# A change to a kernel

A Trainium2 kernel in Tile for eight cores. Each change is traced through the code before it is run; then its result is given, and at the end why.

## The inputs

From the reference program:

~~~python
kernel_name = 'mk_prb_d1_jaxref_r8_8d8976'
~~~

The reference program's inputs, by name, type and shape, before any split over the cores:

~~~text
L0_attn_x: bfloat16 [16, 256, 128]
L0_attn_Wq: bfloat16 [1024, 128]
L0_attn_Wk: bfloat16 [1024, 128]
L0_attn_Wv: bfloat16 [1024, 128]
L0_attn_Wa: bfloat16 [1024, 128]
L0_attn_ba: bfloat16 [1024]
L0_attn_Wb: bfloat16 [16, 128]
L0_attn_bb: bfloat16 [16]
L0_attn_Wg: bfloat16 [16, 128]
L0_attn_bg: bfloat16 [16]
L0_attn_WaR: bfloat16 [1024, 128]
L0_attn_baR: bfloat16 [1024]
L0_attn_Wo: bfloat16 [128, 1024]
L0_attn_ln_w: bfloat16 [128]
L0_attn_ln_b: bfloat16 [128]
L0_ffn_w1_w: bfloat16 [512, 128]
L0_ffn_w1_s: bfloat16 [512]
L0_ffn_w2_w: bfloat16 [512, 128]
L0_ffn_w2_s: bfloat16 [512]
L0_ffn_h1_w: bfloat16 [512, 512]
L0_ffn_h1_s: bfloat16 [512]
L0_ffn_h2_w: bfloat16 [512, 512]
L0_ffn_h2_s: bfloat16 [512]
L0_ffn_w3_w: bfloat16 [128, 512]
L0_ffn_w3_s: bfloat16 [128]
~~~

## The kernel

This version passes the check below.

~~~python
import numpy as np
import ml_dtypes
from contextlib import ExitStack
from concourse import mybir
ACT = mybir.ActivationFunctionType
ALU = mybir.AluOpType
BF = mybir.dt.bfloat16
F32 = mybir.dt.float32
LA_MAX = 220.0
def input_shard_spec():
    return {"L0_attn_x": (("core_a", "core_b", "hbm"), None, None)}
def _consts():
    i = np.arange(128)
    blk = i // 32
    same = (blk[:, None] == blk[None, :])
    tri = same * ((i[:, None] <= i[None, :]).astype(np.float32) - (i[:, None] % 32 <= 15).astype(np.float32))
    mid = ((blk[:, None] == np.arange(4)[None, :]) & (i[:, None] % 32 <= 15)).astype(np.float32)
    mid = np.concatenate([mid, np.zeros((128, 4), np.float32)], 1)
    s = (i % 32)[:, None]
    t = np.arange(32)[None, :]
    d = -(s < t).astype(np.float32)
    p = (s < t).astype(np.float32)
    q = (s <= t).astype(np.float32)
    i32 = (s == t).astype(np.float32)
    seln = np.zeros((128, 8, 32), np.float32)
    selb = np.zeros((128, 8, 128), np.float32)
    for hp in range(8):
        for par in range(2):
            seln[64 * par:64 * par + 64, hp, 2 * hp + par] = 1.0
            for ty in range(3):
                selb[32 * ty + 2 * hp + par, hp, 64 * par:64 * par + 64] = (-0.5, -1.0, -1.0)[ty]
    par = (blk[:, None] % 2 == np.arange(2)[None, :]).astype(np.float32)
    parts = [("par", par), ("ident", np.eye(128, dtype=np.float32)), ("trin", -tri), ("tria", tri), ("mid", mid),
             ("m96", np.concatenate([d, p, q], 1)), ("m64", np.concatenate([d, q], 1)), ("i32", i32),
             ("seln", seln.reshape(128, -1)), ("selb", selb.reshape(128, -1))]
    off, o = {}, 0
    for n, a in parts:
        off[n] = (o, o + a.shape[1])
        o += a.shape[1]
    return np.concatenate([a for _, a in parts], 1), off
def kernel(tc, ins, outs):
    nc = tc.nc
    V, S, G, T = nc.vector, nc.scalar, nc.gpsimd, nc.tensor
    I = {k[3:]: v for k, v in ins.items()}
    out = outs[0]
    with ExitStack() as es:
        c1 = es.enter_context(tc.sbuf_pool(name="c1", bufs=1))
        w2 = es.enter_context(tc.sbuf_pool(name="w2", bufs=2))
        wc = es.enter_context(tc.sbuf_pool(name="wc", bufs=2))
        pg = es.enter_context(tc.psum_pool(name="pg", bufs=8))
        def ps(dt=F32):
            return pg.tile([128, 512 if dt == F32 else 1024], dt, name="ps", tag="ps")
        def mm(o, l, r, start=True, stop=True):
            return T.matmul(o, l, r, start=start, stop=stop, skip_group_check=True)
        def act(o, i, f, **kw):
            return S.activation(o, i, f, **kw)
        def cp(eng, o, i):
            if eng is S:
                S.copy(o, i)
            else:
                V.tensor_copy(out=o, in_=i)
        def tt(o, a, b, op, eng=V):
            eng.tensor_tensor(out=o, in0=a, in1=b, op=op)
        S.preload_act_table_set("natural_log_exp_and_others")
        xt = c1.tile([128, 4, 128], BF, name="xt")
        for hf in range(2):
            nc.sync.dma_start(out=xt[:, 2 * hf:2 * hf + 2, :], in_=I["attn_x"][:, hf * 128:(hf + 1) * 128, :].rearrange("b t d -> t b d"))
        carr, off = _consts()
        ct = nc.inline_tensor(carr.astype(ml_dtypes.bfloat16), name="kconsts")
        cst = c1.tile([128, carr.shape[1]], BF, name="cst")
        nsm = off["trin"][0]
        nc.sync.dma_start(out=cst[:, :nsm], in_=ct[:, :nsm])
        wn = {}
        def wload(n, tg, j, eng):
            if (tg, "t") not in wn:
                wn[tg, "t"] = w2.tile([128, 2, 8, 128], BF, name="n" + tg, tag=tg, bufs=1)
            eng.dma_start(out=wn[tg, "t"][:, j], in_=I["attn_" + n][:, :].rearrange("(r p) d -> p r d", p=128))
            wn[n] = wn[tg, "t"][:, j]
        wload("Wk", "kb", 0, nc.sync)
        wload("Wa", "qb", 0, nc.sync)
        nc.sync.dma_start(out=cst[:, nsm:], in_=ct[:, nsm:])
        barow = c1.tile([128, 1024], BF, name="barow")
        ones = c1.tile([128, 2, 128], BF, name="ones")
        bgb = c1.tile([128, 1], BF, name="bgb")
        bgn = c1.tile([32, 128], BF, name="bgn")
        V.memset(bgb[:], 0.0)
        V.memset(ones[:], 0.0)
        V.memset(ones[0:1, 0, :], 1.0)
        V.memset(ones[32:33, 1, :], 1.0)
        V.memset(barow[:], 0.0)
        lnwb = c1.tile([128, 2], BF, name="lnwb")
        G.dma_start(out=lnwb[:, 0:1], in_=I["attn_ln_w"][:].rearrange("(p o) -> p o", o=1))
        G.dma_start(out=lnwb[:, 1:2], in_=I["attn_ln_b"][:].rearrange("(p o) -> p o", o=1))
        G.dma_start(out=barow[0:1, :], in_=I["attn_ba"][:].rearrange("(o p) -> o p", o=1))
        G.dma_start(out=bgb[32:48, :], in_=I["attn_bb"][:].rearrange("(p o) -> p o", o=1))
        G.dma_start(out=bgb[64:80, :], in_=I["attn_bg"][:].rearrange("(p o) -> p o", o=1))
        G.dma_start(out=bgn[0:16, :], in_=I["attn_Wb"][:, :])
        G.dma_start(out=bgn[16:32, :], in_=I["attn_Wg"][:, :])
        G.dma_start(out=barow[32:33, :], in_=I["attn_baR"][:].rearrange("(o p) -> o p", o=1))
        wload("WaR", "qb", 1, G)
        wload("Wq", "kb", 1, G)
        wload("Wv", "tmp", 0, G)
        G.dma_start(out=wn["tmp", "t"][:, 1], in_=I["attn_Wo"][:, :].rearrange("p (r d) -> p r d", r=8))
        wn["Wo"] = wn["tmp", "t"][:, 1]
        def C(n):
            return cst[:, off[n][0]:off[n][1]]
        ident, trin, tria = C("ident"), C("trin"), C("tria")
        midm = C("mid")[:, 0:4]
        m96, m64, i32 = C("m96"), C("m64"), C("i32")
        seln = C("seln").rearrange("p (h m) -> p h m", h=8)
        def bc(m, n):
            return m.unsqueeze(1).to_broadcast([128, n, m.shape[1]])
        epst = c1.tile([128, 1], F32, name="epst")
        V.memset(epst[:], 1e-5)
        st = c1.tile([128, 4, 6], F32, name="st")
        mv = c1.tile([128, 4, 2], F32, name="mv")
        for k in range(4):
            V.bn_stats(out=st[:, k, :], in_=xt[:, k, :])
            V.bn_aggr(out=mv[:, k, :], in_=st[:, k, :])
        rs = c1.tile([128, 4, 4], F32, name="rs")
        act(rs[:, :, 0], mv[:, :, 1], ACT.Ln, bias=epst[:])
        act(rs[:, :, 0], rs[:, :, 0], ACT.Exp, scale=-0.5)
        tt(rs[:, :, 1], rs[:, :, 0], rs[:, :, 0], ALU.mult)
        tt(rs[:, :, 1], rs[:, :, 1], mv[:, :, 1], ALU.mult)
        act(rs[:, :, 2], rs[:, :, 1], ACT.Ln, bias=epst[:])
        act(rs[:, :, 2], rs[:, :, 2], ACT.Exp, scale=-0.5)
        tt(rs[:, :, 3], rs[:, :, 2], rs[:, :, 0], ALU.mult)
        xn2 = c1.tile([128, 4, 128], BF, name="xn2")
        for k in range(4):
            V.tensor_scalar(out=xn2[:, k, :], in0=xt[:, k, :], scalar1=mv[:, k, 0:1], scalar2=rs[:, k, 3:4], op0=ALU.subtract, op1=ALU.mult)
        lnf = c1.tile([128, 2], F32, name="lnf")
        V.tensor_copy(out=lnf[:], in_=lnwb[:])
        xn2T = c1.tile([128, 512], BF, name="xn2T")
        p_ = ps(BF)
        for k in range(4):
            T.transpose(p_[:, k * 128:(k + 1) * 128], xn2[:, k, :], ident)
        V.tensor_scalar(out=xn2T[:], in0=p_[:, 0:512], scalar1=lnf[:, 0:1], scalar2=lnf[:, 1:2], op0=ALU.mult, op1=ALU.add)
        Fh = c1.tile([96, 4, 256], BF, name="Fh")
        G.memset(Fh[:], 0.0)
        nbg = c1.tile([128, 1], F32, name="nbg")
        lnbias = c1.tile([128, 1], F32, name="lnbias")
        V.memset(lnbias[0:32, :], 0.0)
        V.memset(lnbias[32:64, :], 1.0)
        V.memset(lnbias[64:128, :], 1.0)
        bgT = c1.tile([128, 2, 32], BF, name="bgT")
        V.memset(bgT[:], 0.0)
        def trans(dst, blocks, eng):
            p_ = ps(BF)
            for i, bl in enumerate(blocks):
                T.transpose(p_[:, i * 128:(i + 1) * 128], bl, ident)
            cp(eng, dst, p_[:, 0:128 * len(blocks)])
        WT = {}
        def wtrans(n, eng):
            WT[n] = c1.tile([128, 1024], BF, name="T" + n)
            trans(WT[n][:], [wn[n][:, r, :] for r in range(8)], eng)
        wtrans("Wk", S)
        wtrans("Wa", V)
        par = c1.tile([128, 2], F32, name="par")
        V.tensor_copy(out=par[:], in_=C("par"))
        wtrans("WaR", S)
        p_ = ps(BF)
        T.transpose(p_[:, 0:32], bgn[:], ident[0:32, 0:32])
        V.tensor_copy(out=bgT[:, :, 0:16], in_=p_[:, 0:32].rearrange("p (t h) -> p t h", t=2))
        G.tensor_scalar(out=nbg[:], in0=bgb[:], scalar1=-1.0, scalar2=None, op0=ALU.mult)
        Vt, Us, Ur, Ss, Sr, oT = {}, {}, {}, {}, {}, {}
        fsc = c1.tile([128, 2, 8, 2, 8], F32, name="fsc")
        H = [dict(), dict()]
        def alloc(hf):
            d = H[hf]
            d["KPQ"] = w2.tile([128, 8, 8, 96], BF, name="KPQ", tag="KPQ")
            d["KQR"] = w2.tile([128, 8, 8, 64], BF, name="KQR", tag="KQR")
            d["KnT"] = [w2.tile([128, 8, 4, 64], BF, name=f"KnT{s}", tag=f"KnT{s}") for s in range(2)]
            d["Gpq"] = w2.tile([128, 32, 96], BF, name="Gpq", tag="Gpq")
            d["Gqr"] = w2.tile([128, 32, 64], BF, name="Gqr", tag="Gqr")
            d["MT"] = [w2.tile([128, 32, 64], BF, name=f"MT{s}", tag=f"MT{s}") for s in range(2)]
        def phaseA(hf):
            d = H[hf]
            alloc(hf)
            n0 = hf * 256
            xs = xn2T[:, n0:n0 + 256]
            kb = w2.tile([128, 8, 256], BF, name="kb", tag="kb", bufs=1)
            qb = w2.tile([128, 8, 256], BF, name="qb", tag="qb", bufs=1)
            sp = w2.tile([128, 2, 2, 1024], BF, name="sp", tag="sp", bufs=1)
            def proj(dst, W, eng):
                for h2 in range(4):
                    p_ = ps()
                    for j in range(2):
                        mm(p_[:, j * 256:(j + 1) * 256], WT[W][:, (2 * h2 + j) * 128:(2 * h2 + j + 1) * 128], xs)
                    cp(eng, dst[:, 2 * h2:2 * h2 + 2, :], p_[:].rearrange("p (j n) -> p j n", j=2))
                    yield
            def alpha(si, W):
                for b in range(2):
                    ea = sp[:, si, b, :]
                    for j in range(2):
                        p_ = ps()
                        mm(p_[:], ones[:, si, :], barow[:, j * 512:(j + 1) * 512], start=True, stop=False)
                        mm(p_[:], xn2T[:, n0 + b * 128:n0 + (b + 1) * 128], WT[W][:, j * 512:(j + 1) * 512], start=False, stop=True)
                        act(sp[:, si, b, j * 512:(j + 1) * 512], p_[:], ACT.Exp, scale=-1.0)
                        yield
                    V.tensor_scalar(out=ea, in0=ea, scalar1=LA_MAX, scalar2=None, op0=ALU.min)
                    act(ea, ea, ACT.Ln, bias=1.0)
            yield from proj(kb, "Wk", V)
            yield from alpha(0, "Wa")
            k2 = w2.tile([128, 8, 256], BF, name="k2", tag="tmp", bufs=1)
            tt(k2[:], kb[:], kb[:], ALU.mult)
            p_ = ps()
            mm(p_[32:64, 0:256], bgT[:, 0, :], xs)
            mm(p_[64:96, 0:256], bgT[:, 1, :], xs)
            for hp in range(8):
                mm(p_[0:32, 0:256], seln[:, hp, :], k2[:, hp, :], start=hp == 0, stop=hp == 7)
            E = w2.tile([96, 256], F32, name="E", tag="E", bufs=1)
            act(E[32:64, :], p_[32:64, 0:256], ACT.Exp, scale=-1.0, bias=nbg[32:64, :])
            act(E[64:96, :], p_[64:96, 0:256], ACT.Exp, scale=-1.0, bias=nbg[64:96, :])
            V.tensor_scalar(out=E[0:32, :], in0=p_[0:32, 0:256], scalar1=1e-24, scalar2=None, op0=ALU.max)
            V.tensor_scalar(out=E[:], in0=E[:], scalar1=1e30, scalar2=None, op0=ALU.min)
            F = w2.tile([96, 256], F32, name="F", tag="F", bufs=1)
            act(F[:], E[:], ACT.Ln, bias=lnbias[0:96, :])
            for ty in range(3):
                r3 = slice(32 * ty, 32 * ty + 32)
                V.tensor_copy(out=Fh[r3, ty, :], in_=F[r3, :])
            tt(Fh[0:32, 3, :], F[0:32, :], Fh[0:32, 0, :], ALU.subtract)
            yield
            if hf == 0:
                wtrans("Wq", V)
                wtrans("Wv", V)
                wtrans("Wo", S)
                yield
            yield from alpha(1, "WaR")
            rnb = w2.tile([128, 8, 256], BF, name="rnb", tag="tmp", bufs=1)
            def sb(hp):
                return C("selb")[0:96, hp * 128:(hp + 1) * 128]
            for h2 in range(4):
                p_ = ps()
                for j in range(2):
                    mm(p_[:, j * 256:(j + 1) * 256], sb(2 * h2 + j), Fh[:, 0, :], start=True, stop=False)
                    mm(p_[:, j * 256:(j + 1) * 256], sb(2 * h2 + j), Fh[:, 3, :], start=False, stop=True)
                act(rnb[:, 2 * h2:2 * h2 + 2, :], p_[:].rearrange("p (j n) -> p j n", j=2), ACT.Exp)
                yield
            kh = kb
            tt(kh[:], kb[:], rnb[:], ALU.mult)
            yield from proj(qb, "Wq", S)
            AA = w2.tile([128, 2, 8, 8, 34], BF, name="AA", tag="AA", bufs=1)
            Ai = w2.tile([128, 2, 2, 8, 128], BF, name="Ai", tag="Ai", bufs=1)
            d["Kn"] = Kn = [Ai[:, s] for s in range(2)]
            KPQ, KQR = d["KPQ"], d["KQR"]
            pm = ps()
            pmv = pm[:, 0:128].rearrange("p (s h j) -> p s h j", s=2, h=8)
            for si in range(2):
                for hp in range(8):
                    for b in range(2):
                        mm(pmv[:, si, hp, b * 4:(b + 1) * 4], sp[:, si, b, hp * 128:(hp + 1) * 128], midm)
            RN = w2.tile([128, 2, 8, 2, 4], F32, name="RN", tag="RN")
            d["RN"] = RN
            act(AA[:, :, :, :, 1], pmv, ACT.Exp)
            act(RN[:].rearrange("p s h b c -> p s h (b c)"), pmv, ACT.Exp, scale=-1.0)
            yield
            kx = [None, None]
            for g in range(2):
                hs = slice(4 * g, 4 * g + 4)
                for hp in range(4 * g, 4 * g + 4):
                    pd = ps()
                    pdv = pd[:].rearrange("p (s n) -> p s n", s=2)
                    for si in range(2):
                        for b in range(2):
                            mm(pdv[:, si, b * 128:(b + 1) * 128], sp[:, si, b, hp * 128:(hp + 1) * 128], trin)
                    act(AA[:, :, hp, :, 2:34], pdv.rearrange("p s (j t) -> p s j t", j=8), ACT.Exp)
                    yield
                    pn = ps()
                    pnv = pn[:].rearrange("p (s n) -> p s n", s=2)
                    for si in range(2):
                        mm(pnv[:, si, :], sb(hp), Fh[:, 1 + si, :], start=si == 0, stop=False)
                    for si in range(2):
                        for b in range(2):
                            mm(pnv[:, si, b * 128:(b + 1) * 128], sp[:, si, b, hp * 128:(hp + 1) * 128], tria, start=False, stop=True)
                    act(Ai[:, :, :, hp, :], pnv.rearrange("p s (b n) -> p s b n", b=2), ACT.Exp)
                    yield
                khv = kh[:, hs, :].rearrange("p h (j t) -> p h j t", j=8)
                qv = qb[:, hs, :].rearrange("p h (j t) -> p h j t", j=8)
                def av(si, o):
                    return AA[:, si, hs, :, o:o + 32]
                tt(KPQ[:, hs, :, 0:32], khv, av(0, 2), ALU.mult)
                for si in range(2):
                    for b in range(2):
                        tt(Kn[si][:, b, hs], kh[:, hs, b * 128:(b + 1) * 128], Kn[si][:, b, hs], ALU.mult)
                    if si == 0:
                        tt(KQR[:, hs, :, 0:32], khv, av(1, 2), ALU.mult)
                tt(KPQ[:, hs, :, 32:64], khv, av(0, 1), ALU.mult, G)
                tt(KPQ[:, hs, :, 64:96], qv, av(0, 2), ALU.mult, V if g or hf == 0 else G)
                tt(KQR[:, hs, :, 32:64], qv, av(1, 2), ALU.mult, V if g == 0 or hf == 0 else G)
                d["ready", g] = True
                yield
            fv = fsc[:, :, :, :, 4 * hf:4 * hf + 4]
            for si in range(2):
                A33 = AA[:, si].rearrange("p h (b c) x -> p h b c x", b=2)
                tt(fv[:, si, :, :, 0:3], A33[:, :, :, 0:3, 33], RN[:, si, :, :, 1:4], ALU.mult)
                if hf == 0:
                    V.tensor_copy(out=fsc[:, si, :, :, 3], in_=A33[:, :, :, 3, 33])
            Vn = w2.tile([128, 2, 2, 512], BF, name="Vn", tag="sp", bufs=1)
            wv = WT["Wv"][:].rearrange("k (h p i) -> k h p i", h=8, p=2)
            for b in range(2):
                for p in range(2):
                    p_ = ps()
                    mm(p_[:].rearrange("p (h i) -> p h i", h=8), xn2T[:, n0 + b * 128:n0 + b * 128 + 128], wv[:, :, p, :])
                    cp(V if p else S, Vn[:, b, p, :], p_[:])
                yield
            for cc in range(4):
                v_ = Vt[4 * hf + cc] = wc.tile([128, 512], BF, name="Vt", tag="Vt", bufs=5)
                for p in range(2):
                    for b in range(2):
                        y = 2 * b + p
                        nc.sync.dma_start(out=v_[32 * y:32 * y + 32, :], in_=Vn[32 * cc:32 * cc + 32, b, p, :])
            for si in range(2):
                kx = w2.tile([128, 2, 8, 128], BF, name="kx", tag="tmp", bufs=1)
                kt = d["KnT"][si]
                for b in range(2):
                    trans(kx[:, b].rearrange("p h n -> p (h n)"), [Kn[si][:, b, hp, :] for hp in range(8)], S)
                    for cc in range(4):
                        for p in range(2):
                            y = 2 * b + p
                            nc.sync.dma_start(out=kt[32 * y:32 * y + 32, :, cc, :], in_=kx[32 * cc:32 * cc + 32, b, :, 64 * p:64 * p + 64])
                    yield
        YP = [(2 * b + p, p, b) for p in range(2) for b in range(2)]
        def inv(hf, si, g):
            d = H[hf]
            us = range(16 * g, 16 * g + 16)
            gs = slice(16 * g, 16 * g + 16)
            kn = d["Kn"][si]
            rhs = (d["KPQ"], d["KQR"])[si]
            tg = f"{si}{g}"
            gt, n, mask = ((d["Gpq"], 96, m96), (d["Gqr"], 64, m64))[si]
            G_ = gt[:, gs, :]
            per = 4 if si == 0 else 8
            PB = wc.tile([128, 16, 64], BF, name="PB", tag="PB" + tg, bufs=1)
            PM = wc.tile([128, 16, 64], BF, name="PM", tag="PM" + tg, bufs=1)
            for u0 in range(0, 16, per):
                p_ = ps()
                pv = p_[:, 0:per * n].rearrange("p (u n) -> p u n", n=n)
                for u in range(u0, u0 + per):
                    hp, cc = 4 * g + u // 4, u % 4
                    for y, p, b in YP:
                        mm(pv[32 * y:32 * y + 32, u - u0, :], kn[64 * p:64 * p + 64, b, hp, cc * 32:cc * 32 + 32],
                           rhs[64 * p:64 * p + 64, hp, b * 4 + cc, 0:n])
                tt(G_[:, u0:u0 + per, :], pv, bc(mask, per), ALU.mult)
                yield
            def pair(dst, src):
                V.tensor_scalar(out=dst[:, :, 0:32], in0=src, scalar1=par[:, 0:1], scalar2=None, op0=ALU.mult)
                act(dst[:, :, 32:64], src, ACT.Copy, scale=par[:, 1:2])
            def ptile():
                return wc.tile([128, 16, 32], BF, name="P", tag="P", bufs=2)
            def transp(src):
                P = ptile()
                V.transpose(out=P[:], in_=src)
                for i in range(2):
                    V.tensor_scalar(out=PB[:, :, 32 * i:32 * i + 32], in0=P[:], scalar1=par[:, i:i + 1], scalar2=None, op0=ALU.mult)
            PT0 = G_[:, :, 0:32]
            fl = "p u n -> p (u n)"
            transp(PT0)
            tt(PM[:, :, 32:64], PT0, bc(i32, 16), ALU.add)
            yield
            def addm(o, m):
                for b in range(2):
                    q = slice(64 * b, 64 * b + 64)
                    mm(o[q], ident[q, 64 * b:64 * b + 64], m[q], start=False)
            def sq(rhs_, n, u0=0, nu=16):
                pv = ps()[:, 0:nu * n].rearrange("p (u n) -> p u n", n=n)
                for u in range(u0, u0 + nu):
                    for b in range(2):
                        q = slice(64 * b, 64 * b + 64)
                        mm(pv[q, u - u0, :], PB[q, u, :], rhs_[q, u, :], start=u == u0, stop=False)
                return pv
            pv = sq(PT0, 32)
            cp(S, PM[:, :, 0:32], pv)
            transp(PM[:, :, 0:32])
            yield
            for k in range(3):
                for u0 in (0, 8):
                    us_ = slice(u0, u0 + 8)
                    pv = sq(PM, 64, u0, 8)
                    addm(pv[:, :, 32:64], PM[:, us_, 32:64])
                    cp(S, PM[:, us_, :], pv)
                transp(PM[:, :, 0:32])
                yield
            pv = sq(PM[:, :, 32:64], 32)
            addm(pv, PM[:, :, 32:64])
            pair(d["MT"][si][:, gs, :], pv)
            yield
        rr = {}
        def link(c, si):
            hf, cc = c // 4, c % 4
            d = H[hf]
            K = (d["KPQ"], d["KQR"])[si]
            Sh = (Ss, Sr)[si]
            Uh = (Us, Ur)[si]
            if c == 4:
                for b in range(2):
                    sv = Sh[4][b][:].rearrange("p (h i) -> p h i", h=8)
                    tt(sv, sv, d["RN"][:, si, :, b, 0].unsqueeze(2).to_broadcast([128, 8, 64]), ALU.mult)
            src = Vt[c][:] if si == 0 else rr[c][:]
            if c > 0:
                px = ps()
                for hp in range(8):
                    for y, p, b in YP:
                        mm(px[32 * y:32 * y + 32, hp * 64:(hp + 1) * 64], K[64 * p:64 * p + 64, hp, b * 4 + cc, 0:32],
                           Sh[c][b][64 * p:64 * p + 64, hp * 64:(hp + 1) * 64])
                rhs = wc.tile([128, 512], BF, name="rhs", tag=f"rhs{si}", bufs=1)
                tt(rhs[:], src, px[:], ALU.subtract)
                rh = rhs[:]
                yield
            else:
                rh = src
            pu = ps()
            U = Uh[c] = wc.tile([128, 512], BF, name=f"U{si}", tag=f"U{si}", bufs=2)
            for hp in range(8):
                for b in range(2):
                    q = slice(64 * b, 64 * b + 64)
                    mm(pu[q, hp * 64:(hp + 1) * 64], d["MT"][si][q, hp * 4 + cc, :], rh[q, hp * 64:(hp + 1) * 64])
            S.copy(U[:], pu[:])
            yield
            if c < 7:
                Sh[c + 1] = [wc.tile([128, 512], BF, name=f"S{si}{b}", tag=f"S{si}{b}", bufs=3 - si) for b in range(2)]
                for b in range(2):
                    pst = ps()
                    if c > 0:
                        mm(pst[:], ident, Sh[c][b][:], start=True, stop=False)
                    for hp in range(8):
                        for p in range(2):
                            q = slice(32 * (2 * b + p), 32 * (2 * b + p) + 32)
                            mm(pst[64 * p:64 * p + 64, hp * 64:(hp + 1) * 64],
                               d["KnT"][si][q, hp, cc, :], U[q, hp * 64:(hp + 1) * 64], start=(c == 0), stop=True)
                    tt(Sh[c + 1][b][:].rearrange("p (h i) -> p h i", h=8), pst[:].rearrange("p (h i) -> p h i", h=8),
                       fsc[:, si, :, b, c].unsqueeze(2).to_broadcast([128, 8, 64]), ALU.mult)
                yield
            if si == 0:
                pp = ps()
                if c > 0:
                    for hp in range(8):
                        for y, p, b in YP:
                            mm(pp[32 * y:32 * y + 32, hp * 64:(hp + 1) * 64], K[64 * p:64 * p + 64, hp, b * 4 + cc, 32:64],
                               Sh[c][b][64 * p:64 * p + 64, hp * 64:(hp + 1) * 64], start=hp == 0, stop=False)
                for hp in range(8):
                    for y, p, b in YP:
                        q = slice(32 * y, 32 * y + 32)
                        mm(pp[q, hp * 64:(hp + 1) * 64], d["Gpq"][q, hp * 4 + cc, 32:64], U[q, hp * 64:(hp + 1) * 64],
                           start=(c == 0), stop=True)
                r_ = rr[c] = wc.tile([128, 512], BF, name="rr", tag="rr", bufs=2)
                tt(r_[:], Vt[c][:], pp[:], ALU.subtract)
                V.tensor_scalar(out=r_[:], in0=r_[:], scalar1=1.0, scalar2=-1.0, op0=ALU.min, op1=ALU.max)
                yield
        def ochunk(c):
            hf, cc = c // 4, c % 4
            d = H[hf]
            for b in range(2):
                if cc == 0:
                    oT[hf, b] = wc.tile([128, 8, 128], BF, name="oT", tag=f"oT{b}", bufs=1)
                po = ps()
                pv = po[:, 0:256].rearrange("p (h n) -> p h n", h=8)
                if c > 0:
                    for hp in range(8):
                        for p in range(2):
                            q = slice(64 * p, 64 * p + 64)
                            mm(pv[q, hp, :], Ss[c][b][q, hp * 64:(hp + 1) * 64], d["KPQ"][q, hp, b * 4 + cc, 64:96], start=hp == 0, stop=False)
                            mm(pv[q, hp, :], Sr[c][b][q, hp * 64:(hp + 1) * 64], d["KQR"][q, hp, b * 4 + cc, 32:64], start=False, stop=False)
                for hp in range(8):
                    for p in range(2):
                        q = slice(64 * p, 64 * p + 64)
                        y = slice(32 * (2 * b + p), 32 * (2 * b + p) + 32)
                        mm(pv[q, hp, :], Us[c][y, hp * 64:(hp + 1) * 64], d["Gpq"][y, hp * 4 + cc, 64:96], start=(c == 0 and hp == 0), stop=False)
                        mm(pv[q, hp, :], Ur[c][y, hp * 64:(hp + 1) * 64], d["Gqr"][y, hp * 4 + cc, 32:64], start=False, stop=True)
                S.copy(oT[hf, b][:, :, cc * 32:(cc + 1) * 32], pv)
                yield
            if cc == 3:
                outproj(hf)
                yield
        res = c1.tile([128, 4, 128], F32, name="res")
        def ffn():
            fA = w2.tile([128, 2, 4, 512], BF, name="fA", tag="AA", bufs=1)
            fB = w2.tile([128, 3584], BF, name="fB", tag="sp", bufs=1)
            fn = {"h1": fA[:, 0], "h2": fA[:, 1], "w1": fB[:, 0:512].rearrange("p (r d) -> p r d", r=4),
                  "w2": fB[:, 512:1024].rearrange("p (r d) -> p r d", r=4)}
            nw3, w3s = fB[:, 2048:2560], fB[:, 2560:3072]
            fsb = c1.tile([128, 17], BF, name="fsb")
            for i, n in enumerate(("w1", "w2", "h1", "h2")):
                nc.sync.dma_start(out=fsb[:, 4 * i:4 * i + 4], in_=I["ffn_%s_s" % n][:].rearrange("(o p) -> p o", p=128))
            nc.sync.dma_start(out=fsb[:, 16:17], in_=I["ffn_w3_s"][:].rearrange("(p o) -> p o", o=1))
            for n in ("w1", "w2", "h1", "h2"):
                nc.sync.dma_start(out=fn[n], in_=I["ffn_%s_w" % n][:, :].rearrange("(r p) d -> p r d", p=128))
            nc.sync.dma_start(out=nw3, in_=I["ffn_w3_w"][:, :])
            ft = w2.tile([128, 4, 512], BF, name="ft", tag="KnT0")
            xn = ft[:, 0].rearrange("p (k d) -> p k d", k=4)
            xnf = w2.tile([128, 4, 128], F32, name="xnf", tag="tmp", bufs=1)
            for k in range(4):
                G.tensor_scalar(out=xnf[:, k, :], in0=xt[:, k, :], scalar1=mv[:, k, 0:1], scalar2=rs[:, k, 0:1], op0=ALU.subtract, op1=ALU.mult)
            G.tensor_copy(out=xn, in_=xnf[:])
            tt(res[:], xnf[:], xt[:], ALU.add, G)
            yield
            fs = c1.tile([128, 17], F32, name="fs")
            V.tensor_copy(out=fs[:], in_=fsb[:])
            xnT = ft[:, 1]
            trans(xnT, [xn[:, k, :] for k in range(4)], V)
            yield
            w1T = ft[:, 2]
            w2T = ft[:, 3]
            trans(w1T, [fn["w1"][:, r, :] for r in range(4)], V)
            yield
            trans(w2T, [fn["w2"][:, r, :] for r in range(4)], S)
            yield
            hT = {}
            hTt = w2.tile([128, 2, 4, 512], BF, name="hTt", tag="Ai", bufs=1)
            for i, n in enumerate(("h1", "h2")):
                hT[n] = hTt[:, i]
                for ib in range(0, 4, 2):
                    p_ = ps(BF)
                    for j in range(2):
                        for ob in range(4):
                            T.transpose(p_[:, j * 512 + ob * 128:j * 512 + (ob + 1) * 128], fn[n][:, ob, (ib + j) * 128:(ib + j + 1) * 128], ident)
                    cp(V if ib else S, hT[n][:, ib:ib + 2, :], p_[:].rearrange("p (j n) -> p j n", j=2))
                    yield
            V.tensor_scalar(out=w3s, in0=nw3, scalar1=fs[:, 16:17], scalar2=None, op0=ALU.mult)
            w3T = fB[:, 3072:3584].rearrange("p (a b) -> p a b", a=4)
            trans(fB[:, 3072:3584], [w3s[:, i * 128:(i + 1) * 128] for i in range(4)], V)
            yield
            s1 = w2.tile([128, 4, 512], BF, name="s1", tag="kb", bufs=1)
            for ob in range(4):
                pa = ps()
                mm(pa[:], w1T[:, ob * 128:(ob + 1) * 128], xnT)
                act(s1[:, ob, :], pa[:], ACT.Silu, scale=fs[:, ob:ob + 1])
                pb = ps()
                mm(pb[:], w2T[:, ob * 128:(ob + 1) * 128], xnT)
                V.scalar_tensor_tensor(out=s1[:, ob, :], in0=pb[:], scalar=fs[:, 4 + ob:5 + ob], in1=s1[:, ob, :], op0=ALU.mult, op1=ALU.mult)
                yield
            cur = s1
            for li, n in enumerate(("h1", "h2")):
                nx = w2.tile([128, 4, 512], BF, name="g" + n, tag=("qb", "tmp")[li], bufs=1)
                for ob in range(4):
                    pa = ps()
                    for ib in range(4):
                        mm(pa[:], hT[n][:, ib, ob * 128:(ob + 1) * 128], cur[:, ib, :], start=ib == 0, stop=ib == 3)
                    act(nx[:, ob, :], pa[:], ACT.Gelu, scale=fs[:, 8 + 4 * li + ob:9 + 4 * li + ob])
                    yield
                cur = nx
            pf = ps()
            for k in range(4):
                for ib in range(4):
                    mm(pf[:, k * 128:(k + 1) * 128], cur[:, ib, k * 128:(k + 1) * 128], w3T[:, ib, :], start=ib == 0, stop=ib == 3)
            tt(res[:], res[:], pf[:].rearrange("p (k d) -> p k d", k=4), ALU.add)
            yield
        att = {}
        def outproj(hf):
            WoT = WT["Wo"][:].rearrange("p (h d) -> p h d", h=8)
            pf = ps()
            for b in range(2):
                for hp in range(8):
                    mm(pf[:, b * 128:(b + 1) * 128], oT[hf, b][:, hp, :], WoT[:, hp, :], start=hp == 0, stop=hp == 7)
            if hf == 0:
                att[hf] = c1.tile([128, 256], F32, name="att")[:]
                S.copy(att[hf], pf[:, 0:256])
            else:
                att[hf] = pf[:, 0:256]
        def outphase(hf):
            mine = c1.tile([128, 2, 128], BF, name=f"mine{hf}")
            tt(mine[:], att[hf].rearrange("p (b d) -> p b d", b=2), res[:, 2 * hf:2 * hf + 2, :], ALU.add)
            every = w2.tile([128, 8, 256], BF, name=f"every{hf}", tag=("kb", "qb")[hf], bufs=1)
            with tc.collective(replica_groups=[list(range(8))], shared_outs=[every[:]], sems=1) as cc:
                (recv,) = cc.sems
                cc.remote_dma_broadcast_einops(every[:], mine[:].rearrange("p b d -> p (b d)"), remote_sem=recv, repeat="R p f -> S p R f")
                cc.wait_inc(recv, 16, acquire=[every[:]])
            nc.sync.dma_start(out=out[:, hf * 128:(hf + 1) * 128, :].rearrange("r t d -> t r d"),
                              in_=every[:].rearrange("p r (b d) -> p (r b) d", b=2))
        def rrobin(*gens):
            gens = list(gens)
            while gens:
                for g_ in list(gens):
                    try:
                        next(g_)
                    except StopIteration:
                        gens.remove(g_)
        def until(gen, cond):
            for _ in gen:
                if cond():
                    return
        def lockstep(*gens):
            gens = list(gens)
            while gens:
                for g_ in list(gens):
                    try:
                        next(g_)
                    except StopIteration:
                        gens.remove(g_)
                yield
        def links(lo, hi, rtail):
            for c in range(lo, hi):
                gl = [link(c, 0)]
                if c > 0:
                    gl.append(link(c - 1, 1))
                yield from lockstep(*gl)
                if c > 0:
                    yield from ochunk(c - 1)
            if rtail:
                yield from link(hi - 1, 1)
                yield from ochunk(hi - 1)
        def mix(*pairs):
            live = [[g_, w_, 0.0] for g_, w_ in pairs]
            while live:
                for e in list(live):
                    e[2] += e[1]
                    while e[2] >= 1:
                        e[2] -= 1
                        try:
                            next(e[0])
                        except StopIteration:
                            live.remove(e)
                            break
                yield
        def run(gen):
            for _ in gen:
                pass
        def seq(*gens):
            for g_ in gens:
                yield from g_
        a0 = phaseA(0)
        until(a0, lambda: H[0].get(("ready", 0)))
        i00, i10 = inv(0, 0, 0), inv(0, 1, 0)
        until(mix((a0, 1), (i00, 0.4), (i10, 0.4)), lambda: H[0].get(("ready", 1)))
        a1 = phaseA(1)
        inv0 = lockstep(i00, i10, inv(0, 0, 1), inv(0, 1, 1))
        until(mix((inv0, 1), (a0, 1)), lambda: a0.gi_frame is None)
        alive = lambda g_: g_.gi_frame is not None
        m = mix((inv0, 1), (a1, 2))
        until(m, lambda: not alive(inv0))
        def a1gen():
            for _ in a1:
                yield
                if H[1].get(("ready", 1)):
                    break
            yield from lockstep(a1, inv(1, 0, 0), inv(1, 1, 0), inv(1, 0, 1), inv(1, 1, 1))
        run(mix((links(0, 4, False), 1), (a1gen(), 1)))
        run(mix((links(4, 8, True), 1), (ffn(), 1)))
        outphase(0)
        outphase(1)
~~~

## The check

Each version is built for the chip and then run in the instruction-level simulator with its race detector on. The run must end, and the outputs must be finite and agree with the reference within bounds. A version can fail by a data race, a semaphore race, a deadlock, NaN or inf, wrong values, a read of memory that it has not written, or a refusal by the build. The simulator fills memory that was never written with NaN and refuses most reads of bytes that still belong to an earlier tile. Tile gives a tile its slot at its first write; tiles of one tag take their slots in the order in which the code first writes them, while other ready work may be reordered; a deadlock over slots is found when the kernel is built. The race detector takes semaphore waits and drains, with what follows from them, as order. Queue order serves between TensorE's matmuls and transposes, except in the row-tile case below; on another engine it does not order a compute instruction's write after an earlier compute instruction's read, whatever the distance. It also counts as data races, when nothing orders them, two engines on one PSUM bank and 32-partition quadrant, reads included; two matmuls from different row tiles of one tiling mode into one bank and quadrant; and two Pool instructions in which different Q7 cores both read or both write the same 16 partitions, the cores being counted from each operand's start partition. A wait on an engine's compute instruction covers its earlier compute instructions. Most reads of SBUF or PSUM bytes last written under another tensor's name are refused, padding included.

## Change 1, to the kernel above

~~~diff
--- before.py
+++ after.py
@@ -44,6 +44,7 @@
     I = {k[3:]: v for k, v in ins.items()}
     out = outs[0]
     with ExitStack() as es:
+        es.enter_context(tc.manual_schedule(engines={mybir.EngineType.DVE, mybir.EngineType.Activation, mybir.EngineType.PE}))
         c1 = es.enter_context(tc.sbuf_pool(name="c1", bufs=1))
         w2 = es.enter_context(tc.sbuf_pool(name="w2", bufs=2))
         wc = es.enter_context(tc.sbuf_pool(name="wc", bufs=2))
~~~

### Trace

1. The diff has one hunk. It enters `tc.manual_schedule(engines={mybir.EngineType.DVE, mybir.EngineType.Activation, mybir.EngineType.PE})` before the pools open, for the whole kernel. No tile, shape, tag, `bufs`, semaphore or operand changes. GpSimd and SP are not listed. The only thing touched is the instruction order on VectorE, ScalarE and TensorE.

2. What the context does in detail is in no printed line. Its name and its engine set state that those three engines keep the order in which the code issues instructions. The rest is traced on that reading. `mybir` is imported, and the context is held by the same `ExitStack` as the pools, so no name is missing from the printed code.

3. With order fixed, the uses that free a needed slot must not stand, on a pinned engine, behind the next tile's first write or behind work that depends on that write. Question for PSUM: does any `ps` tile outlive eight later ones? In `phaseA`, `inv`, `link` and `ochunk` each `ps()` is drained before the next yield. The exception is `att[hf] = pf[:, 0:256]` for hf=1, held until `outphase(1)`. `links(4, 8, True)` gives about 33 yields and `ffn()` 22 at equal weight, so `ffn` has ended before that `pf` is written. The eight PSUM buffers do not block.

4. Tags `oT0` and `oT1`, one buffer each: `oT[0, b]` is written in `ochunk(0)` through `ochunk(3)` and read by `outproj(0)` at the end of `ochunk(3)`. `oT[1, b]` is first written in `ochunk(4)`, later in code order. This order serves.

5. Tag `qb`, one buffer: the staging tile holds Wa (j=0) and WaR (j=1). `wtrans("Wa", V)` and `wtrans("WaR", S)` both run before `a0` starts, and `proj(qb, "Wq", S)` comes well after. This order serves too.

6. Tag `kb`, one buffer: `wload("Wk", "kb", 0, nc.sync)` and `wload("Wq", "kb", 1, G)` put both weights in one staging tile. Its readers are the transposes of `wtrans("Wk", S)`, before `phaseA`, and of `wtrans("Wq", V)`, inside `phaseA(0)` under `if hf == 0:`. The new tile `kb = w2.tile([128, 8, 256], ..., tag="kb", bufs=1)` is first written by `yield from proj(kb, "Wk", V)`, the first work in `phaseA(0)`. So its first write stands before the last reader of the tile whose slot it needs.

7. Run by hand. TensorE issues the two matmuls for h2=0 into a `ps` tile. VectorE reaches `cp(eng, dst[:, 0:2, :], ...)`, the first write of `kb`. The slot belongs to the staging tile until the eight Wq transposes have read it, so VectorE stops there. TensorE may go on through the other `proj` matmuls and some of `alpha(0, "Wa")`, as far as PSUM slots allow.

8. Can TensorE reach those transposes anyway? Between them and `proj` stands `mm(p_[0:32, 0:256], seln[:, hp, :], k2[:, hp, :], ...)`. Its input comes from `tt(k2[:], kb[:], kb[:], ALU.mult)` on VectorE, behind the blocked copy. TensorE therefore cannot pass this matmul. The cycle is: `kb` copy waits for the Wq transposes, these wait behind the `seln` matmuls, these wait for `k2`, and `k2` waits for the `kb` copy.

9. Was something closing this in the earlier version? There other ready work may be reordered. Apart from their turn in the slot order of tag `ps`, the Wq transposes need only the loaded weights, `ident` and a PSUM slot, so TensorE could take them ahead of the stalled chain. The pinned engines lose exactly that freedom. GpSimd and SP, left free, issue none of the instructions in the cycle.

10. Tag `tmp` shows a second case. The staging tile holds Wv and Wo, read by `wtrans("Wv", V)` and `wtrans("Wo", S)`. `k2`, with `tag="tmp", bufs=1`, is first written before both. Even if `kb` had its slot, the `k2` write would wait for transposes queued behind the `seln` matmuls that read `k2`.

11. Numeric values, races and space are not altered by the line; a fixed order only adds order. The fault is the slot cycle on `kb`, with `tmp` behind it. It needs no particular timing: on any schedule that keeps code order on VectorE and TensorE, the slot is never released. The forecast is a deadlock over slots, found as the kernel is built. The remaining doubt is the context's unseen meaning: a looser one could let the kernel pass.

Verdict before the run: it deadlocks (chance of passing: 7 in 100).

### Result

The version deadlocked.

~~~text
concourse.bass_interp.DeadlockException: Deadlock detected!
Tile kb_234 (needed by I-240, InstTensorCopy from kernel.py::62) is waiting for a slot of tag 'kb' (without tag= or offset=, a tile's tag is its name) of pool 'w2' (bufs=1); all of that tag's slots are held by nkb_114.
If the tiles on a line above must be live at the same time, raise bufs= for their tag or give some of them another tag.
Core 0, ins I-244, InstTensorCopy from kernel.py::62 deadlocked waiting for instruction I-240, InstTensorCopy from kernel.py::62 to start in instruction I-244
Core 0, ins I-248, InstTensorCopy from kernel.py::62 deadlocked waiting for instruction I-244, InstTensorCopy from kernel.py::62 to start in instruction I-248
Core 0, ins I-261, InstTensorScalarPtr from kernel.py::201 deadlocked waiting for instruction I-252, InstTensorCopy from kernel.py::62 to start in instruction I-261
Core 0, ins I-262, InstActivation from kernel.py::57 deadlocked waiting for instruction I-261, InstTensorScalarPtr from kernel.py::201 to complete in instruction I-262
Core 0, ins I-266, InstActivation from kernel.py::57 deadlocked waiting for instruction I-262, InstActivation from kernel.py::57 to start in instruction I-266
Core 0, ins I-270, InstActivation from kernel.py::57 deadlocked waiting for instruction I-266, InstActivation from kernel.py::57 to start in instruction I-270
Core 0, ins I-271, InstTensorScalarPtr from kernel.py::201 deadlocked waiting for instruction I-266, InstActivation from kernel.py::57 to complete in instruction I-271
Core 0, ins I-271, InstTensorScalarPtr from kernel.py::201 deadlocked waiting for instruction I-270, InstActivation from kernel.py::57 to complete in instruction I-271
Core 0, ins I-271, InstTensorScalarPtr from kernel.py::201 deadlocked waiting for inst
~~~

## Trying a fix

Steps 6 to 8 found this fault: kb_234, first written by I-240 (the `proj` copy), wants the one `kb` slot that nkb_114 holds. The pinned orders put the Wq transposes behind it. Moving all three `wtrans` calls before `a0` also ends step 10's case on `tmp`. The message is cut.

~~~diff
--- before.py
+++ after.py
@@ -160,4 +160,7 @@
         V.tensor_copy(out=par[:], in_=C("par"))
         wtrans("WaR", S)
+        wtrans("Wq", V)
+        wtrans("Wv", V)
+        wtrans("Wo", S)
         p_ = ps(BF)
         T.transpose(p_[:, 0:32], bgn[:], ident[0:32, 0:32])
@@ -222,9 +225,4 @@
             tt(Fh[0:32, 3, :], F[0:32, :], Fh[0:32, 0, :], ALU.subtract)
             yield
-            if hf == 0:
-                wtrans("Wq", V)
-                wtrans("Wv", V)
-                wtrans("Wo", S)
-                yield
             yield from alpha(1, "WaR")
             rnb = w2.tile([128, 8, 256], BF, name="rnb", tag="tmp", bufs=1)
~~~

Every reader of the staging tiles in `kb`, `qb` and `tmp` now precedes the next tile's first write, and no tile is added. Dropping one yield shifts no reader past a reuse. `Vt` remains: with five buffers, `Vt[5]` waits for `link(0, 0)`, but SP is free and no pinned work before that link needs it. The `S`, `U`, `rr` and `Ai` tags hold in code order. The main risk is an unseen rule of the context. Chance of passing: 88 in 100.

The patched version passed the check.

The run confirms that putting the three transpose groups before `a0` frees both slots, and that no other slot cycle, `Vt` included, stops the build; the patched version was not run on a chip. It cures the fault for the check and keeps the change whole. It gives up running these transposes within `phaseA(0)`. By the same rule the block could stand, still under `if hf == 0:`, just before `yield from proj(kb, "Wk", V)`; that place was not run. The `kb` and `tmp` moves were not tested apart.

## Why change 1 failed

The deciding rule, from the text of the check: a tile takes its slot at its first write, so that write waits until the slot's earlier holder is released. On engines held to code order, the holder's last readers must then not stand behind work that depends on that write.

The same lines stand in the kernel that passes. Free order protected them there, since the transposes, apart from their turn in the slot order of tag `ps`, need only loaded weights, `ident` and a PSUM slot.

On a chip. The build stops while the instructions are being ordered, so no program exists and nothing reaches a chip.

The trace in hindsight. Steps 6 to 8 decided it. The yield counts in step 3 hold: `links(4, 8, True)` gives 19 + 9 + 5 = 33, and `ffn()` 22.

Step 2 read the context's meaning from its name. The printed waits "to start" bear it out for VectorE and ScalarE. For TensorE it rests on the deadlock and on the pass once the transposes had been moved ahead in code; that also removes most of the doubt left in step 11.

Step 10's second case, `tmp`, follows from the code but is not in the printed part of the message. The patched version lacks it, since `wtrans("Wv", V)` and `wtrans("Wo", S)` now stand before `k2` is written; no run showed that case alone.

To carry over. When a change pins engines to code order, find for each tag the tile whose slot the new tile takes (with one buffer, the tile before it). No use of that older tile may stand, on a pinned engine, behind the new tile's first write or behind work that depends on that write. A use that comes later in the code but is not held behind such work does no harm. Staging tiles that share a tag with later work tiles are a good place to start.
